# A change to a kernel

A Trainium2 kernel in Tile. Each change is traced through the code before it is run; then its result is given, and at the end why.

## The inputs

From the reference program:

~~~python
kernel_name = 'mk_conv_preact_d2_conv_nchw64_07db83'
~~~

The reference program's inputs, by name, type and shape:

~~~text
x: float32 [4, 64, 256, 256]
L0_conv_w_in: float32 [510, 64]
L0_conv_w_dw: float32 [170, 1, 3, 3]
L0_conv_fft_weight: float32 [170, 1, 1, 8, 5]
L0_conv_w_out: float32 [64, 170]
L1_conv_ln1_g: float32 [2, 64]
L1_conv_ln1_b: float32 [2, 64]
L1_conv_lam_re: float32 [2, 64]
L1_conv_lam_im: float32 [2, 64]
L1_conv_B_re: float32 [2, 64, 64]
L1_conv_B_im: float32 [2, 64, 64]
L1_conv_C_re: float32 [2, 64, 128]
L1_conv_C_im: float32 [2, 64, 128]
L1_conv_D: float32 [2, 64]
L1_conv_log_step: float32 [2, 64]
L1_conv_ln2_g: float32 [2, 64]
L1_conv_ln2_b: float32 [2, 64]
L1_conv_ff_enc: float32 [2, 64, 64]
L1_conv_ff_dec: float32 [2, 64, 64]
L1_conv_fusion_w: float32 [64, 128]
L1_conv_fusion_b: float32 [64]
~~~

## The kernel

This version passes the check below. Parts that the changes do not touch are left out, as marked.

~~~python
import math
from contextlib import ExitStack
import numpy as np
import concourse.bass as bass
import concourse.tile as tile
from concourse import mybir
from concourse._compat import with_exitstack
F32 = mybir.dt.float32
I32 = mybir.dt.int32
AF = mybir.ActivationFunctionType
ALU = mybir.AluOpType
PSUM = bass.MemoryType.PSUM
DRAM = bass.MemoryType.DRAM
C = 64
HID = 170
S = 256
P = 128
GROUPS = (64, 64, 42)
LN_EPS = 1e-5
GN_EPS = 1e-5
R0 = 8
NS0 = S // R0
R1 = 16
NS1 = S // R1
NCH = S * S // 16
SEG = 512
NSEG = NCH // SEG
def _layout(parts):
    at, n = {}, 0
    for name, width in parts:
        at[name] = (n, width)
        n += width
    return at, n
CONST_AT, CONST_N = _layout(
    [("ident", 128), ("swap", 128), ("nswap", 128), ("cen", 128), ("gm", 128), ("q2t", 128),
     ("qi2", 128), ("selt", 128), ("on2", 2), ("sgn", 1)]
)
W0_AT, W0_N = _layout([("gw", 384), ("ow", 384), ("wfr", 340), ("fwt", 170)])
PRM = ("lre", "lim", "lst", "d", "g1", "b1", "g2", "b2")
W1_AT, W1_N = _layout(
    [("bst", 64), ("bsw", 64), ("cf1", 64), ("cf2", 64), ("cb1", 64), ("cb2", 64),
     ("enc", 128), ("dec", 64), ("ft", 64)] + [(n, 1) for n in PRM] + [("fb", 1)]
)
def _constants():
    out = np.zeros((P, CONST_N), np.float64)
    def put(name, a):
        o, w = CONST_AT[name]
        out[: a.shape[0], o : o + w] = a
    eye = np.eye(P)
    swap = np.roll(eye, C, axis=0)
    put("ident", eye)
    put("swap", swap)
    put("nswap", -swap)
    put("cen", eye - np.kron(np.eye(2), np.full((C, C), 1.0 / C)))
    pair = np.kron(np.eye(C // 2), np.ones((2, 2)))
    put("gm", np.kron(np.ones((2, 2)), pair) / 4.0)
    put("on2", np.kron(np.eye(2), np.full((C, 1), 1.0 / C)))
    put("sgn", np.concatenate([-np.ones((C, 1)), np.ones((C, 1))]))
    r, c = np.meshgrid(np.arange(8), np.arange(8), indexing="ij")
    q, sel = [], []
    for k1 in range(8):
        for k2 in range(5):
            own = k1 in (0, 4) and k2 in (0, 4)
            if k2 in (0, 4) and k1 > 4:
                continue
            w = np.zeros(40)
            w[k1 * 5 + k2] += 0.5
            w[((8 - k1) % 8 if k2 in (0, 4) else k1) * 5 + k2] += 0.5
            ang = 2 * np.pi * (k1 * r + k2 * c) / 8
            q.append(np.cos(ang).ravel() / 8 * (1 if own else math.sqrt(2)))
            sel.append(w)
            if not own:
                q.append(np.sin(ang).ravel() / 8 * math.sqrt(2))
                sel.append(w)
    q, sel = np.array(q), np.array(sel)
    assert q.shape == (64, 64) and np.allclose(q @ q.T, np.eye(64))
    q = q.reshape(64, 8, 8)
    q2t = np.zeros((8, 2, 8, 2, 64))
    for pc in range(2):
        q2t[:, pc, :, pc, :] = q.transpose(1, 2, 0)
    q2t = q2t.reshape(128, 128)
    put("q2t", q2t)
    qi2 = q2t.reshape(4, 2, 16, 128).transpose(3, 1, 0, 2)
    put("qi2", qi2.reshape(128, 128))
    put("selt", np.concatenate([sel, sel]).T)
    return out.astype(np.float32)
@with_exitstack
def tile_kernel(ctx: ExitStack, tc: tile.TileContext, x, cst, w0, winp, wdwp, w1, out):
    nc = tc.nc
    nb = x.shape[0]
    def new(pool, shape, tag, bufs=None, dt=F32):
        return pool.tile(shape, dt, tag=tag, name=tag, **({} if bufs is None else {"bufs": bufs}))
    cpool = ctx.enter_context(tc.tile_pool(name="const", bufs=1))
    dpool = ctx.enter_context(tc.tile_pool(name="scratch", bufs=1, space=DRAM))
    gpool = ctx.enter_context(tc.tile_pool(name="gn", bufs=2))
    ct = new(cpool, [P, CONST_N], "ct")
    nc.sync.dma_start(out=ct, in_=cst)
    def con(name):
        o, w = CONST_AT[name]
        return ct[:, o : o + w]
    ident, swap, nswap = con("ident"), con("swap"), con("nswap")
    mhalf = new(cpool, [P, 32], "mhalf")
    nc.vector.memset(mhalf, -0.5)
    x1d = [new(dpool, [C, S, S], f"x1d{b}") for b in range(nb)]
    moments2 = [new(cpool, [P, 2], f"mv2_{b}") for b in range(nb)]
    def group_norm(mv, psum, tag, keep):
        ps = new(psum, [P, 512], tag)
        nc.tensor.matmul(ps[:, 0:1], lhsT=con("gm"), rhs=mv[:, 0:1], start=True, stop=True)
        nm = new(gpool, [P, 1], f"nm{keep}")
        nc.vector.tensor_scalar(nm, ps[:, 0:1], -1.0, None, ALU.mult)
        dev = new(gpool, [P, 1], "dev")
        nc.vector.tensor_tensor(dev, mv[:, 0:1], nm, ALU.add)
        var = new(gpool, [P, 1], "var")
        nc.vector.scalar_tensor_tensor(var, dev, dev, mv[:, 1:2], ALU.mult, ALU.add)
        ps2 = new(psum, [P, 512], tag)
        nc.tensor.matmul(ps2[:, 0:1], lhsT=con("gm"), rhs=var, start=True, stop=True)
        ve = new(gpool, [P, 1], "ve")
        nc.vector.tensor_scalar(ve, ps2[:, 0:1], GN_EPS, None, ALU.add)
        rs = new(gpool, [P, 1], f"rs{keep}")
        nc.gpsimd.tensor_tensor(rs, ve, mhalf[:, 0:1], ALU.pow)
        return nm, rs
    def normalise(o, i, nm, rs):
        nc.gpsimd.tensor_scalar(o, i, nm, rs, ALU.add, ALU.mult)
    with ExitStack() as l0:
        wp = l0.enter_context(tc.tile_pool(name="w0", bufs=1))
        ld = l0.enter_context(tc.tile_pool(name="ld0", bufs=2))
        wk = l0.enter_context(tc.tile_pool(name="wk0", bufs=2))
        pp = l0.enter_context(tc.tile_pool(name="ps0", bufs=2, space=PSUM))
        w0t = new(wp, [P, W0_N], "w0t")
        nc.sync.dma_start(out=w0t, in_=w0)
        def wt0(name):
            o, w = W0_AT[name]
            return w0t[:, o : o + w]
        gw = wt0("gw").rearrange("p (g m) -> p g m", g=3)
        ow = wt0("ow").rearrange("p (g m) -> p g m", g=3)
        sw = new(wp, [P, 18, P], "sw")
        with tc.tile_pool(name="prep0", bufs=1) as prep:
            dw = new(prep, [P, 18 * P], "dw")
            nc.sync.dma_start(out=sw.rearrange("p a b -> p (a b)"), in_=winp)
            nc.sync.dma_start(out=dw, in_=wdwp)
            nc.vector.tensor_tensor(sw.rearrange("p a b -> p (a b)"), sw.rearrange("p a b -> p (a b)"), dw, ALU.mult)
        wsp = new(wp, [P, 2, HID], "wsp")
        ps = new(pp, [P, 512], "f1", 1)
        nc.tensor.matmul(ps[:, :HID], lhsT=con("selt")[0:40, :], rhs=wt0("fwt")[0:40, :], start=True, stop=True)
        for k in range(2):
            nc.vector.tensor_copy(wsp[:, k, :], ps[:, :HID])
        def stat_chunk(b, s, stats):
            t = new(ld, [P, 4 * S], "sx", 3)
            for h in range(2):
                nc.sync.dma_start(
                    out=t[h * C : (h + 1) * C, :].rearrange("p (r w) -> p r w", r=4),
                    in_=x[b, :, h * 128 + s * 4 : h * 128 + s * 4 + 4, :],
                )
            for h in range(2):
                nc.vector.bn_stats(stats[:, 2 * s + h, :], t[:, h * 512 : (h + 1) * 512])
        out_stats = {}
        def load(b, s, nm, rs):
            if s == 0:
                out_stats[b] = new(wk, [P, 2 * NS0, 6], "stats2")
            r0 = s * R0
            er = new(ld, [P, 4, S], "er")
            pr = new(ld, [P, R0, 128], "pr")
            at = new(ld, [P, 5, S + 2], "at")
            for k in range(2):
                h = slice(k * C, (k + 1) * C)
                nc.sync.dma_start(out=pr[h], in_=x[b, :, r0 : r0 + R0, k * 128 : (k + 1) * 128])
            for k in range(2):
                h = slice(k * C, (k + 1) * C)
                lo = 1 if (s == 0 and k == 0) else 0
                hi = 4 if (s == NS0 - 1 and k == 1) else 5
                f = r0 - 1 + k + 2 * lo
                nc.sync.dma_start(out=at[h, lo:hi, 1 : S + 1], in_=x[b, :, f : f + 2 * (hi - lo) - 1 : 2, :])
                nc.sync.dma_start(out=er[h], in_=x[b, :, r0 + k : r0 + R0 : 2, :])
            pn = new(wk, [P, 8, R0, 16], "pn")
            normalise(pn, pr.rearrange("p r (j c) -> p j r c", c=16), nm, rs)
            nc.gpsimd.memset(at[:, :, 0 : S + 2 : S + 1], 0.0)
            lo, hi = (1 if s == 0 else 0), (4 if s == NS0 - 1 else 5)
            normalise(at[:, lo:hi, 1 : S + 1], at[:, lo:hi, 1 : S + 1], nm, rs)
            if s == 0:
                nc.gpsimd.memset(at[0:C, 0, 1 : S + 1], 0.0)
                normalise(at[C:P, 0, 1 : S + 1], at[C:P, 0, 1 : S + 1], nm[C:P], rs[C:P])
            if s == NS0 - 1:
                nc.gpsimd.memset(at[C:P, 4, 1 : S + 1], 0.0)
                normalise(at[0:C, 4, 1 : S + 1], at[0:C, 4, 1 : S + 1], nm[0:C], rs[0:C])
            en = new(wk, [P, 4, S], "en")
            normalise(en, er, nm, rs)
            hw = new(wk, [P, 8, 2, HID], "hw")
            return {"er": er, "at": at, "pn": pn, "en": en, "hw": hw, "b": b, "s": s, "stats2": out_stats[b]}
        def spec1(t, j):
            ps = new(pp, [P, 512], "f1", 1)
            nc.tensor.matmul(ps[:, : 2 * HID], lhsT=t["pn"][:, j].rearrange("p r c -> p (r c)"), rhs=wt0("wfr"), start=True, stop=True)
            hs = new(wk, [P, 2 * HID], "hs", 3)
            nc.scalar.copy(hs, ps[:, : 2 * HID])
            t["hs", j] = hs
        def spec2(t, j):
            ps = new(pp, [P, 512], "f2", 1)
            nc.tensor.matmul(ps[:, : 2 * HID], lhsT=con("q2t"), rhs=t.pop(("hs", j)), start=True, stop=True)
            nc.vector.tensor_tensor(
                t["hw"][:, j], ps[:, : 2 * HID].rearrange("p (k c) -> p k c", k=2), wsp, ALU.mult
            )
        def spectral(t):
            for j in range(8):
                spec1(t, j)
                if j:
                    spec2(t, j - 1)
                yield
            spec2(t, 7)
            yield
        def conv(t, half, g):
            c0 = half * 128
            ps = new(pp, [P, 4, 128], "sp")
            def tap(side, dx, first=False, last=False):
                nc.tensor.matmul(
                    ps, lhsT=sw[:, (g * 2 + side) * 3 + dx, :],
                    rhs=t["at"][:, side : side + 4, c0 + dx : c0 + dx + 128], start=first, stop=last,
                )
            tap(0, 0, first=True)
            n = GROUPS[g]
            for j in range(8):
                for o in range(2):
                    nc.tensor.matmul(
                        ps[o * C : o * C + n, :, j * 16 : (j + 1) * 16],
                        lhsT=t["hw"][:, j, half, g * C : g * C + n],
                        rhs=con("qi2")[:, o * C : (o + 1) * C].rearrange("p (m c) -> p m c", m=4),
                        start=False, stop=False,
                    )
            for side, dx in ((0, 1), (0, 2), (1, 0), (1, 1)):
                tap(side, dx)
            tap(1, 2, last=True)
            pg = new(pp, [P, 4, 128], "gate")
            nc.tensor.matmul(pg, lhsT=gw[:, g, :], rhs=t["en"][:, :, c0 : c0 + 128], start=True, stop=True)
            ge = new(wk, [P, 4, 128], "ge")
            nc.scalar.activation(ge, pg, AF.Gelu)
            fu = new(wk, [P, 4, 128], "fu")
            nc.vector.tensor_tensor(fu, ps, ge, ALU.mult)
            t["fu", half, g] = fu
        def project(t, half, g):
            if g == 0:
                t["po"] = new(pp, [P, 4, 128], "po")
            po = t["po"]
            nc.tensor.matmul(po, lhsT=ow[:, g, :], rhs=t.pop(("fu", half, g)), start=(g == 0), stop=(g == 2))
            if g < 2:
                return
            if half == 0:
                t["x1"] = new(wk, [P, 4, S], "x1")
            c0 = half * 128
            o = t["x1"][:, :, c0 : c0 + 128]
            nc.vector.tensor_tensor(o, po, t["er"][:, :, c0 : c0 + 128], ALU.add)
            nc.vector.bn_stats(t["stats2"][:, 2 * t["s"] + half, :], o)
            if half == 1:
                if t["s"] == NS0 - 1:
                    moments(moments2[t["b"]], t["stats2"])
                r0 = t["s"] * R0
                for k in range(2):
                    nc.sync.dma_start(
                        out=x1d[t["b"]][:, r0 + k : r0 + R0 : 2, :], in_=t["x1"][k * C : (k + 1) * C]
                    )
        def moments(mv, stats):
            nc.vector.bn_aggr(mv, stats.rearrange("p a b -> p (a b)"))
            return mv
        stats1 = new(wk, [P, 2 * NS0, 6], "stats1")
        for s in range(NS0):
            stat_chunk(0, s, stats1)
        norm = group_norm(moments(new(gpool, [P, 2], "mv"), stats1), pp, "gate", "1")
        cur = load(0, 0, *norm)
        for _ in spectral(cur):
            pass
        lag = None
        nxt_stats = None
        for b in range(nb):
            for s in range(NS0):
                if b + 1 < nb:
                    if s == 0:
                        nxt_stats = new(wk, [P, 2 * NS0, 6], "stats1")
                    stat_chunk(b + 1, s, nxt_stats)
                if s + 1 < NS0:
                    nxt = load(b, s + 1, *norm)
                elif b + 1 < nb:
                    norm = group_norm(moments(new(gpool, [P, 2], "mv"), nxt_stats), pp, "gate", "1")
                    nxt = load(b + 1, 0, *norm)
                else:
                    nxt = None
                steps = spectral(nxt) if nxt is not None else iter(())
                for half in range(2):
                    for g in range(3):
                        conv(cur, half, g)
                        if lag is not None:
                            project(*lag)
                        lag = (cur, half, g)
                        for _ in range(1 if g else 2):
                            next(steps, None)
                for _ in steps:
                    pass
                cur = nxt
        project(*lag)
    NA, NB = (16, 8), (33, 25)
    wda = [new(dpool, [P, NA[d] * P], f"wda{d}") for d in range(2)]
    wdb = [new(dpool, [P, NB[d] * P], f"wdb{d}") for d in range(2)]
    fxd = [new(dpool, [NS1, 2, P, 8 * S], f"fxd{b}") for b in range(nb)]
    prm = [new(cpool, [P, 9], f"prm{d}") for d in range(2)]
    decay = [new(cpool, [P, 1], f"decay{d}") for d in range(2)]
# ... lines 302 to 306 left out
    TS, TT, STT = nc.vector.tensor_scalar, nc.vector.tensor_tensor, nc.vector.scalar_tensor_tensor
    MAGIC = 12582912.0
    def par(d, name):
        k = (PRM + ("fb",)).index(name)
        return prm[d][:, k : k + 1]
    with ExitStack() as l1w:
        sp = l1w.enter_context(tc.tile_pool(name="prep1", bufs=1))
        pp = l1w.enter_context(tc.tile_pool(name="psw", bufs=4, space=PSUM))
        n_tmp = [0]
        def tmp(n=1, dt=F32):
            n_tmp[0] += 1
            return new(sp, [P, n], f"tmp{n_tmp[0]}", None, dt)
        def exp(v):
            a, n, r, p = tmp(), tmp(), tmp(), tmp()
# ... lines 321 to 337 left out
        def sincos(v):
# ... lines 339 to 342 left out
            rest = 2 * math.pi - 6.28125
            mid = float(np.float32(round(rest * 2**21) / 2**21))
            STT(r, n, -mid, r, ALU.mult, ALU.add)
            STT(r, n, -(rest - mid), r, ALU.mult, ALU.add)
# ... lines 347 to 353 left out
        def cmul(o_r, o_i, a_r, a_i, b_r, b_i):
            n = a_r.shape[-1]
            u, v = new(sp, [P, 256], "cm_u"), new(sp, [P, 256], "cm_v")
            TS(u[:, :n], a_i, b_i, None, ALU.mult)
            TS(v[:, :n], a_i, b_r, None, ALU.mult)
            STT(o_r, a_r, b_r, u[:, :n], ALU.mult, ALU.subtract)
            STT(o_i, a_r, b_i, v[:, :n], ALU.mult, ALU.add)
        def mul(a, b):
            o = tmp()
            TT(o, a, b, ALU.mult)
            return o
# ... lines 365 to 367 left out
        for d in range(2):
            wt = new(sp, [P, W1_N], "w1t")
            nc.sync.dma_start(out=wt, in_=w1[d])
            def w(name):
                o, n = W1_AT[name]
                return wt[:, o : o + n]
# ... lines 374 to 383 left out
            TT(step[d], mag, mag, ALU.mult)
            pr, pi = new(sp, [P, 17], "pr"), new(sp, [P, 17], "pi")
            nc.vector.memset(pr[:, 0:1], 1.0)
            nc.vector.memset(pi[:, 0:1], 0.0)
            nc.vector.tensor_copy(pr[:, 1:2], lbr)
            nc.vector.tensor_copy(pi[:, 1:2], lbi)
            for n in (1, 2, 4, 8):
                o = slice(n + 1, 2 * n + 1)
                cmul(pr[:, o], pi[:, o], pr[:, 1 : n + 1], pi[:, 1 : n + 1], pr[:, n : n + 1], pi[:, n : n + 1])
            nr, den, di = tmp(), mul(lre, lre), tmp()
            TS(nr, lbr, -1.0, None, ALU.add)
# ... lines 395 to 400 left out
            qr, qi = mul(qr, di), mul(qi, di)
            wr, wi = new(sp, [P, 17], "wr"), new(sp, [P, 17], "wi")
            cmul(wr, wi, pr, pi, qr, qi)
            def cols(tag):
                return new(sp, [P, 8], tag + "r"), new(sp, [P, 8], tag + "i")
            er, ei = new(sp, [P, 9], "pher"), new(sp, [P, 9], "phei")
            nc.vector.memset(er[:, 0:1], 1.0)
            nc.vector.memset(ei[:, 0:1], 0.0)
            cmul(er[:, 1:2], ei[:, 1:2], cs, sn, cs, sn)
            for n in (1, 2, 4):
                o = slice(n + 1, 2 * n + 1)
                cmul(er[:, o], ei[:, o], er[:, 1 : n + 1], ei[:, 1 : n + 1], er[:, n : n + 1], ei[:, n : n + 1])
            (e1r, e1i), (e2r, e2i), (ar, ai), (br, bi) = cols("ea"), cols("eb"), cols("ca"), cols("cb")
            cmul(e1r, e1i, er[:, 0:8], ei[:, 0:8], lbr, lbi)
            cmul(e2r, e2i, e1r, e1i, lbr, lbi)
            eneg = new(sp, [P, 8], "eneg")
            TS(eneg, ei[:, 1:9], -1.0, None, ALU.mult)
            cmul(ar, ai, er[:, 1:9], eneg, qr, qi)
            cmul(br, bi, ar, ai, lbr, lbi)
            (sr, si_), (dr, di_) = cols("su"), cols("di")
            for o, w_, op in ((sr, wr, ALU.add), (si_, wi, ALU.add), (dr, wr, ALU.subtract), (di_, wi, ALU.subtract)):
                TT(o, w_[:, 15:7:-1], w_[:, 0:8], op)
                TS(o, o, 0.5, None, ALU.mult)
# ... lines 424 to 433 left out
            ur, ui = r, i
            turns = new(sp, [P, 2, SEG], "turns")
            co, si = turns[:, 0], turns[:, 1]
            nc.vector.memset(co[:, 0:1], 1.0)
            nc.vector.memset(si[:, 0:1], 0.0)
            n = 1
            while n < SEG:
# ... lines 441 to 444 left out
                n *= 2
            TS(si, si, con("sgn"), None, ALU.mult)
            nc.sync.dma_start(out=turnd[d], in_=turns)
            su = tmp()
            TT(su, ui, con("sgn"), ALU.mult)
            TS(rot[d], ident, ur, None, ALU.mult)
            STT(rot[d], nswap, su, rot[d], ALU.mult, ALU.add)
            bsw = new(sp, [P, C], "bsw")
            TS(bsw, w("bsw"), con("sgn"), None, ALU.mult)
            u = new(sp, [P, C], "gu")
            def gmat(o, r, i):
                TS(u, w("bst"), r, None, ALU.mult)
                STT(o, bsw, i, u, ALU.mult, ALU.add)
            gx, gl = new(sp, [P, 7, C], "gx"), new(sp, [P, 7, C], "gl")
            gs, gd = new(sp, [P, 8, C], "gs"), new(sp, [P, 8, C], "gd")
            gb = new(sp, [P, 2, C], "gb")
            for j in range(7):
                gmat(gx[:, j], ar[:, j : j + 1], ai[:, j : j + 1])
# ... lines 463 to 466 left out
            for j in range(2):
                gmat(gb[:, j], wr[:, j : j + 1], wi[:, j : j + 1])
            wta = new(sp, [P, 16, P], "wta")
            wtb = new(sp, [P, 33, P], "wtb")
            def turned(o, *halves):
                ps = new(pp, [P, 512], "pw")
                for h, m in enumerate(halves):
                    nc.tensor.matmul(ps[h * C : (h + 1) * C, :P], lhsT=m, rhs=ident, start=True, stop=True)
                nc.vector.tensor_copy(o, ps[:, :P])
            for k, g in enumerate((gs, gd)):
                if d == 1:
                    for r in range(4):
                        turned(wta[:, k * 4 + r], g[:, 2 * r], g[:, 2 * r + 1])
                else:
                    for q in range(8):
                        turned(wta[:, k * 8 + q], g[:, q], g[:, q])
            nc.sync.dma_start(out=wda[d], in_=wta[:, : NA[d]].rearrange("p a b -> p (a b)"))
            for j in range(7):
                if d == 1:
                    turned(wtb[:, j], *((gl[:, j], gx[:, j]) if j < 4 else (gx[:, j], gl[:, j])))
                else:
                    turned(wtb[:, j], gl[:, j], gl[:, j])
                    turned(wtb[:, 7 + j], gx[:, j], gx[:, j])
            at_w = 7 if d == 1 else 14
            at_e = 9 if d == 1 else 17
            e0 = new(sp, [P, 2, C], "e0")
            c1, c2 = new(sp, [P, C], "c1"), new(sp, [P, C], "c2")
            for f, (n1, n2) in enumerate((("cf1", "cf2"), ("cb1", "cb2"))):
                TS(c1, w(n1), con("sgn"), -2.0, ALU.mult, ALU.mult)
                TS(c2, w(n2), -2.0, None, ALU.mult)
                def emat(o, r, i):
                    TS(u, c1, r, None, ALU.mult)
                    STT(o, c2, i, u, ALU.mult, ALU.add)
                emat(e0[:, f, :], pr[:, 0:1], pi[:, 0:1])
                for j in range(8):
                    for p, (r, i) in enumerate(((e1r, e1i), (e2r, e2i))):
                        h = 1 - p if (d == 1 and j >= 4) else p
                        emat(wtb[:, at_e + 8 * f + j, h * C : (h + 1) * C], r[:, j : j + 1], i[:, j : j + 1])
            dd = new(sp, [P, P], "dd")
            TS(dd, ident, par(d, "d"), None, ALU.mult)
            def inner(ps, hi, ho, kind):
                terms = ((0, 0), (0, 1)) if kind == 0 else ((1, kind - 1),)
                for n, (j, f) in enumerate(terms):
                    nc.tensor.matmul(
                        ps[hi * C : (hi + 1) * C, ho * C : (ho + 1) * C], lhsT=gb[:, j], rhs=e0[:, f, :],
                        start=(n == 0), stop=(n == len(terms) - 1),
                    )
# ... lines 514 to 550 left out
    stp = ctx.enter_context(tc.tile_pool(name="states", bufs=1))
# ... lines 552 to 556 left out
    def rows_of(s):
        for k in range(2):
            for hi in range(2):
                yield slice(k * C, (k + 1) * C), slice(4 * hi, 4 * hi + 4), s * R1 + 8 * hi + (k ^ hi)
    def along_columns(t, off, s):
        return t[:, off : off + NCH].rearrange("p (g q s) -> p s q g", g=16, q=16)[:, s]
    def along_rows(t, off, s, hi):
        o = off + s * S + hi * 128
        v = t[:, o : o + 128].rearrange("p (r k g) -> p k r g", r=4, k=2)
        return v[:, ::-1] if hi else v
    def variance(psv, i, sq):
        for k in range(4):
            nc.tensor.matmul(
                psv[:, (i * 4 + k) * 2 : (i * 4 + k) * 2 + 2], lhsT=sq[:, k * P : (k + 1) * P],
                rhs=con("on2"), start=True, stop=True,
            )
    def rstd(wk, psv):
        ve, r = new(wk, [P, 32], "ve"), new(wk, [P, 32], "rs")
        nc.vector.tensor_scalar(ve, psv[:, :32], LN_EPS, None, ALU.add)
        nc.gpsimd.tensor_tensor(r, ve, mhalf, ALU.pow)
        w = new(wk, [P, 32, C], "rw", 1)
        nc.vector.tensor_copy(w, r.unsqueeze(2).to_broadcast([P, 32, C]))
        return w
    def spread(ps, r, i):
        for k in range(4):
            n = (i * 4 + k) * 2
            nc.tensor.transpose(ps[:, k * P : (k + 1) * P], r[:, n : n + 2].rearrange("p a c -> p (a c)"), ident)
    def pass_a(b):
        with ExitStack() as es:
            wp = es.enter_context(tc.tile_pool(name="wa", bufs=1))
            ld = es.enter_context(tc.tile_pool(name="lda", bufs=2))
            wk = es.enter_context(tc.tile_pool(name="wka", bufs=2))
            pp = es.enter_context(tc.tile_pool(name="psa", bufs=2, space=PSUM))
# ... lines 590 to 599 left out
            def load(s):
                t = new(ld, [P, 8, S], "x")
                for h, r, row in rows_of(s):
                    nc.sync.dma_start(out=t[h, r], in_=x1d[b][:, row : row + 7 : 2, :])
                return t
# ... lines 605 to 689 left out
    def scan():
        with ExitStack() as es:
            wk = es.enter_context(tc.tile_pool(name="wks", bufs=3))
            pp = es.enter_context(tc.tile_pool(name="pss", bufs=2, space=PSUM))
            wp = es.enter_context(tc.tile_pool(name="ws", bufs=1))
# ... lines 695 to 699 left out
            def view(d, f, k):
                if f == 0:
                    return sf[d][:, 1 + k * SEG : 1 + (k + 1) * SEG]
                return sb[d][:, NCH - (k + 1) * SEG : NCH - k * SEG][:, ::-1]
            def turn(v, d, mat, tag):
                t1, t2 = new(wk, [P, SEG], f"{tag}1"), new(wk, [P, SEG], f"{tag}2")
                nc.vector.tensor_tensor(t1, v, turns[d][:, 0], ALU.mult)
                nc.gpsimd.tensor_tensor(t2, v, turns[d][:, 1], ALU.mult)
                ps = new(pp, [P, SEG], f"p{tag}")
                nc.tensor.matmul(ps, lhsT=ident, rhs=t1, start=True, stop=False)
                nc.tensor.matmul(ps, lhsT=mat, rhs=t2, start=False, stop=True)
                return ps
            todo = [(k, d, f) for k in range(NSEG) for d, f in chains]
            turned, scanned = {}, {}
            def step_scan(k, d, f):
                y = new(wk, [P, SEG], "y")
                nc.vector.tensor_tensor_scan(
                    y, decay[d].to_broadcast([P, SEG]), turned.pop((k, d, f)), init[d, f] if k else 0.0, ALU.mult, ALU.add
                )
                if k + 1 < NSEG:
                    ps = new(pp, [P, 512], "pi")
                    nc.tensor.matmul(ps[:, 0:1], lhsT=rot[d], rhs=y[:, SEG - 1 : SEG], start=True, stop=True)
                    init[d, f] = new(wk, [P, 1], f"in{d}{f}", 2)
                    nc.vector.tensor_copy(init[d, f], ps[:, 0:1])
                scanned[k, d, f] = y
            def step_back(k, d, f):
                ps = turn(scanned.pop((k, d, f)), d, nswap, "o")
                nc.scalar.copy(view(d, f, k), ps)
# ... lines 728 to 735 left out
    def pass_b(b):
        with ExitStack() as es:
            wp = es.enter_context(tc.tile_pool(name="wb", bufs=1))
            ld = es.enter_context(tc.tile_pool(name="ldb", bufs=2))
            wk = es.enter_context(tc.tile_pool(name="wkb", bufs=2))
            pp = es.enter_context(tc.tile_pool(name="psb", bufs=2, space=PSUM))
# ... lines 742 to 744 left out
            def load(s, d):
                fx = new(ld, [P, 8 * S], "fx", 3)
                nc.sync.dma_start(out=fx, in_=fxd[b][s, d])
                return fx
            def load_acc(s):
                t = new(ld, [P, 8, S], "acc", 2)
                for h, r, row in rows_of(s):
                    nc.sync.dma_start(out=t[h, r], in_=x1d[b][:, row : row + 7 : 2, :])
                return t
            def both(j, last):
                return slice(j, last + 1 - j, last - 2 * j) if 2 * j < last else slice(j, last - 1 - j, last - 2 * j)
            def carry(u):
                d, s = u["d"], u["s"]
                u["st"] = st = new(wk, [P, 8, 512], "st")
                if d == 1:
                    for f, t in enumerate((sf[1], sb[1])):
                        nc.scalar.copy(st[:, 0, f * 256 : (f + 1) * 256].rearrange("p (q g) -> p q g", q=16), along_columns(t, f, s))
                    return
                v = st[:, 0].rearrange("p (k f r g) -> p f k r g", k=2, f=2, r=8)
                for f, t in enumerate((sf[0], sb[0])):
                    for hi in range(2):
                        nc.scalar.copy(v[:, f, :, 4 * hi : 4 * hi + 4], along_rows(t, f, s, hi))
# ... lines 767 to 826 left out
            def centre(u, i):
                ps = new(pp, [P, 512], "px", 3)
                nc.tensor.matmul(ps, lhsT=con("cen"), rhs=u.pop(("xr", i)), start=True, stop=True)
                xc, sq = new(wk, [P, 512], "xc", 6), new(wk, [P, 512], "sq")
                nc.scalar.copy(xc, ps)
                nc.scalar.activation(sq, ps, AF.Square)
                u["xc", i], u["sq", i] = xc, sq
            def moment(u, i):
                if i == 0:
                    u["pv"] = new(pp, [P, 512], "pv", 1)
                variance(u["pv"], i, u.pop(("sq", i)))
                if i == 3:
                    u["r"] = rstd(wk, u["pv"])
            def scale(u, i):
                ps = new(pp, [P, 512], "px", 3)
                spread(ps, u["r"], i)
                z = new(wk, [P, 512], "z")
                nc.vector.tensor_tensor(z, u.pop(("xc", i)), ps, ALU.mult)
                u["z", i] = z
# ... lines 846 to 867 left out
            def unit(n):
                s, d = order[n]
                units.append({"s": s, "d": d, "fx": load(s, d)})
# ... lines 871 to 899 left out
def _arrays(i):
# ... lines 901 to 903 left out
    def at0(name):
        o, w = W0_AT[name]
        return w0[:, o : o + w]
    gw, ow = at0("gw").reshape(2, C, 3, 2, C), at0("ow").reshape(2, C, 3, 2, C)
    wfr = at0("wfr").reshape(2, C, 2, HID)
    winp = np.zeros((2, C, 3, 2, 3, 2, C), np.float32)
    wdwp = np.zeros((2, C, 3, 2, 3, 2, C), np.float32)
# ... lines 911 to 929 left out
    for d in range(2):
        def put(name, *halves):
            o, w = W1_AT[name]
            for h, a in enumerate(halves):
                w1[d, h * C : (h + 1) * C, o : o + w] = a
# ... lines 935 to 952 left out
def kernel(**inputs):
# ... lines 954 to 957 left out
    for name, a in _arrays(inputs).items():
        arrays[f"in_{name}_dram"] = a
        args.append(nc.dram_tensor(f"in_{name}_dram", a.shape, mybir.dt.from_np(a.dtype), kind="ExternalInput").ap())
    shape = arrays["in_x_dram"].shape
    args.append(nc.dram_tensor("out_0_dram", shape, F32, kind="ExternalOutput").ap())
# ... lines 963 to 967 left out
~~~

## The check

Each version is built for the chip and then run in the instruction-level simulator with its race detector on. The run must end, and the outputs must be finite and agree with the reference within bounds. A version can fail by a data race, a semaphore race, a deadlock, NaN or inf, wrong values, a read of memory that it has not written, or a refusal by the build. The simulator fills memory that was never written with NaN and refuses most reads of bytes that still belong to an earlier tile. Tile gives a tile its slot at its first write; tiles of one tag take their slots in the order in which the code first writes them, while other ready work may be reordered; a deadlock over slots is found when the kernel is built.

## Change 1, to the kernel above

~~~diff
--- before.py
+++ after.py
@@ -33,7 +33,7 @@
     return at, n
 CONST_AT, CONST_N = _layout(
     [("ident", 128), ("swap", 128), ("nswap", 128), ("cen", 128), ("gm", 128), ("q2t", 128),
-     ("qi2", 128), ("selt", 128), ("on2", 2), ("sgn", 1)]
+     ("qi2", 128), ("qa", 64), ("selt", 128), ("on2", 2), ("sgn", 1)]
 )
 W0_AT, W0_N = _layout([("gw", 384), ("ow", 384), ("wfr", 340), ("fwt", 170)])
 PRM = ("lre", "lim", "lst", "d", "g1", "b1", "g2", "b2")
@@ -74,13 +74,11 @@
                 sel.append(w)
     q, sel = np.array(q), np.array(sel)
     assert q.shape == (64, 64) and np.allclose(q @ q.T, np.eye(64))
-    q = q.reshape(64, 8, 8)
-    q2t = np.zeros((8, 2, 8, 2, 64))
+    put("q2t", np.kron(np.eye(2), q.T))
+    put("qa", np.concatenate([q, q]))
+    qi2 = np.zeros((2, 64, 2, 4, 2, 8))
     for pc in range(2):
-        q2t[:, pc, :, pc, :] = q.transpose(1, 2, 0)
-    q2t = q2t.reshape(128, 128)
-    put("q2t", q2t)
-    qi2 = q2t.reshape(4, 2, 16, 128).transpose(3, 1, 0, 2)
+        qi2[pc, :, :, :, pc] = q.reshape(64, 4, 2, 8).transpose(0, 2, 1, 3)
     put("qi2", qi2.reshape(128, 128))
     put("selt", np.concatenate([sel, sel]).T)
     return out.astype(np.float32)
@@ -103,8 +101,9 @@
     nc.vector.memset(mhalf, -0.5)
     x1d = [new(dpool, [C, S, S], f"x1d{b}") for b in range(nb)]
     moments2 = [new(cpool, [P, 2], f"mv2_{b}") for b in range(nb)]
-    def group_norm(mv, psum, tag, keep):
-        ps = new(psum, [P, 512], tag)
+    def group_norm(mv, psum, tag, keep, bank=(512,)):
+        ps = new(psum, [P, *bank], tag)
+        ps = ps[:, 0] if len(bank) > 1 else ps
         nc.tensor.matmul(ps[:, 0:1], lhsT=con("gm"), rhs=mv[:, 0:1], start=True, stop=True)
         nm = new(gpool, [P, 1], f"nm{keep}")
         nc.vector.tensor_scalar(nm, ps[:, 0:1], -1.0, None, ALU.mult)
@@ -112,7 +111,8 @@
         nc.vector.tensor_tensor(dev, mv[:, 0:1], nm, ALU.add)
         var = new(gpool, [P, 1], "var")
         nc.vector.scalar_tensor_tensor(var, dev, dev, mv[:, 1:2], ALU.mult, ALU.add)
-        ps2 = new(psum, [P, 512], tag)
+        ps2 = new(psum, [P, *bank], tag)
+        ps2 = ps2[:, 0] if len(bank) > 1 else ps2
         nc.tensor.matmul(ps2[:, 0:1], lhsT=con("gm"), rhs=var, start=True, stop=True)
         ve = new(gpool, [P, 1], "ve")
         nc.vector.tensor_scalar(ve, ps2[:, 0:1], GN_EPS, None, ALU.add)
@@ -125,7 +125,8 @@
         wp = l0.enter_context(tc.tile_pool(name="w0", bufs=1))
         ld = l0.enter_context(tc.tile_pool(name="ld0", bufs=2))
         wk = l0.enter_context(tc.tile_pool(name="wk0", bufs=2))
-        pp = l0.enter_context(tc.tile_pool(name="ps0", bufs=2, space=PSUM))
+        pp = l0.enter_context(tc.tile_pool(name="ps0", bufs=1, space=PSUM))
+        pt = l0.enter_context(tc.tile_pool(name="ps0t", bufs=2, space=PSUM))
         w0t = new(wp, [P, W0_N], "w0t")
         nc.sync.dma_start(out=w0t, in_=w0)
         def wt0(name):
@@ -133,17 +134,42 @@
             return w0t[:, o : o + w]
         gw = wt0("gw").rearrange("p (g m) -> p g m", g=3)
         ow = wt0("ow").rearrange("p (g m) -> p g m", g=3)
-        sw = new(wp, [P, 18, P], "sw")
+        ga, oa = new(wp, [P, P], "ga"), new(wp, [P, C], "oa")
+        for h in range(2):
+            p = slice(h * C, (h + 1) * C)
+            nc.vector.tensor_copy(ga[p].rearrange("p (g m) -> p g m", g=2), gw[p, 0:2, p])
+            nc.vector.tensor_copy(oa[p], ow[p, h, p])
+        sw = new(wp, [P, 3, 3, P], "sw")
+        xb = new(wp, [P, P], "xb")
+        taps = new(wp, [P, 9], "taps")
         with tc.tile_pool(name="prep0", bufs=1) as prep:
-            dw = new(prep, [P, 18 * P], "dw")
-            nc.sync.dma_start(out=sw.rearrange("p a b -> p (a b)"), in_=winp)
+            wi, dw = new(prep, [P, 18 * P], "wi"), new(prep, [P, 18 * P], "dw")
+            nc.sync.dma_start(out=wi, in_=winp)
             nc.sync.dma_start(out=dw, in_=wdwp)
-            nc.vector.tensor_tensor(sw.rearrange("p a b -> p (a b)"), sw.rearrange("p a b -> p (a b)"), dw, ALU.mult)
-        wsp = new(wp, [P, 2, HID], "wsp")
-        ps = new(pp, [P, 512], "f1", 1)
-        nc.tensor.matmul(ps[:, :HID], lhsT=con("selt")[0:40, :], rhs=wt0("fwt")[0:40, :], start=True, stop=True)
-        for k in range(2):
-            nc.vector.tensor_copy(wsp[:, k, :], ps[:, :HID])
+            wv, dv = (t.rearrange("p (g s x o n) -> p g s x o n", g=3, s=2, x=3, o=2) for t in (wi, dw))
+            lo, hi, every = slice(0, C), slice(C, P), slice(0, P)
+            for g in range(2):
+                for kind, p, side, o in ((0, every, 0, 0), (1, every, 1, 1), (2, lo, 1, 0), (2, hi, 0, 1)):
+                    nc.vector.tensor_tensor(
+                        sw[p, kind, :, g * C : (g + 1) * C], wv[p, g, side, :, o, :], dv[p, g, side, :, o, :], ALU.mult
+                    )
+            nc.vector.memset(xb, 0.0)
+            for o, p in enumerate((lo, hi)):
+                nc.vector.tensor_copy(xb[p, p], wv[p, 2, 0, 0, o, :])
+            wdv = wdwp.rearrange("p (g s x o n u) -> p g s x o n u", g=3, s=2, x=3, o=2, u=1)
+            for dy in range(3):
+                for dx in range(3):
+                    for k in range(2):
+                        nc.sync.dma_start(
+                            out=taps[k * C : (k + 1) * C, dy * 3 + dx : dy * 3 + dx + 1],
+                            in_=wdv[(dy % 2) * C, 2, dy // 2, dx, 0],
+                        )
+        wsp = new(wp, [P, HID], "wsp")
+        ps = new(pt, [P, 2, 512], "two")
+        nc.tensor.matmul(ps[:, 0, :HID], lhsT=con("selt")[0:40, :], rhs=wt0("fwt")[0:40, :], start=True, stop=True)
+        nc.vector.tensor_copy(wsp, ps[:, 0, :HID])
+        fr = new(pp, [P, 4, 128], "fr")
+        nc.vector.memset(fr, 0.0)
         def stat_chunk(b, s, stats):
             t = new(ld, [P, 4 * S], "sx", 3)
             for h in range(2):
@@ -153,14 +179,14 @@
                 )
             for h in range(2):
                 nc.vector.bn_stats(stats[:, 2 * s + h, :], t[:, h * 512 : (h + 1) * 512])
-        out_stats = {}
+        out_stats, last_at = {}, {}
         def load(b, s, nm, rs):
             if s == 0:
                 out_stats[b] = new(wk, [P, 2 * NS0, 6], "stats2")
             r0 = s * R0
-            er = new(ld, [P, 4, S], "er")
+            er = new(ld, [P, 4, S], "er", 3)
             pr = new(ld, [P, R0, 128], "pr")
-            at = new(ld, [P, 5, S + 2], "at")
+            at = new(ld, [P, 5, S + 2], "at", 3)
             for k in range(2):
                 h = slice(k * C, (k + 1) * C)
                 nc.sync.dma_start(out=pr[h], in_=x[b, :, r0 : r0 + R0, k * 128 : (k + 1) * 128])
@@ -171,8 +197,8 @@
                 f = r0 - 1 + k + 2 * lo
                 nc.sync.dma_start(out=at[h, lo:hi, 1 : S + 1], in_=x[b, :, f : f + 2 * (hi - lo) - 1 : 2, :])
                 nc.sync.dma_start(out=er[h], in_=x[b, :, r0 + k : r0 + R0 : 2, :])
-            pn = new(wk, [P, 8, R0, 16], "pn")
-            normalise(pn, pr.rearrange("p r (j c) -> p j r c", c=16), nm, rs)
+            pn = new(wk, [P, 16, R0, 8], "pn")
+            normalise(pn, pr.rearrange("p r (j c) -> p j r c", c=8), nm, rs)
             nc.gpsimd.memset(at[:, :, 0 : S + 2 : S + 1], 0.0)
             lo, hi = (1 if s == 0 else 0), (4 if s == NS0 - 1 else 5)
             normalise(at[:, lo:hi, 1 : S + 1], at[:, lo:hi, 1 : S + 1], nm, rs)
@@ -184,66 +210,158 @@
                 normalise(at[0:C, 4, 1 : S + 1], at[0:C, 4, 1 : S + 1], nm[0:C], rs[0:C])
             en = new(wk, [P, 4, S], "en")
             normalise(en, er, nm, rs)
-            hw = new(wk, [P, 8, 2, HID], "hw")
-            return {"er": er, "at": at, "pn": pn, "en": en, "hw": hw, "b": b, "s": s, "stats2": out_stats[b]}
-        def spec1(t, j):
-            ps = new(pp, [P, 512], "f1", 1)
-            nc.tensor.matmul(ps[:, : 2 * HID], lhsT=t["pn"][:, j].rearrange("p r c -> p (r c)"), rhs=wt0("wfr"), start=True, stop=True)
-            hs = new(wk, [P, 2 * HID], "hs", 3)
-            nc.scalar.copy(hs, ps[:, : 2 * HID])
-            t["hs", j] = hs
-        def spec2(t, j):
-            ps = new(pp, [P, 512], "f2", 1)
-            nc.tensor.matmul(ps[:, : 2 * HID], lhsT=con("q2t"), rhs=t.pop(("hs", j)), start=True, stop=True)
+            xat, xen = new(wk, [P, 5, S + 2], "xat"), new(wk, [P, 4, S + 2], "xen")
+            for t in (xat, xen):
+                nc.gpsimd.memset(t[:, :, 0 : S + 2 : S + 1], 0.0)
+            return {
+                "er": er, "at": at, "pn": pn, "en": en, "b": b, "s": s, "stats2": out_stats[b], "xat": xat, "xen": xen,
+                "hw": new(wk, [P, 2, 8, HID], "hw"),
+            }
+        TRIPLES = ((0, 3), (3, 6), (6, 8))
+        def spec1(t, i):
+            j0, j1 = TRIPLES[i]
+            ps = new(pt, [P, 2, 512], "two")
+            for j in range(j0, j1):
+                for h in range(2):
+                    p = slice(h * C, (h + 1) * C)
+                    nc.tensor.matmul(
+                        ps[:, h, (j - j0) * HID : (j - j0 + 1) * HID],
+                        lhsT=t["pn"][p, 2 * j : 2 * j + 2].rearrange("p j r c -> p (j r c)"),
+                        rhs=wt0("wfr")[p, h * HID : (h + 1) * HID], start=True, stop=True,
+                    )
+            n = (j1 - j0) * HID
+            hs = new(wk, [P, 2, 3 * HID], "hs")
+            nc.scalar.copy(hs[:, :, :n], ps[:, :, :n])
+            t["hs", i] = hs
+        def spec2(t, i):
+            j0, j1 = TRIPLES[i]
+            n = (j1 - j0) * HID
+            hs = t.pop(("hs", i))
+            ps = new(pt, [P, 2, 512], "two")
+            for h in range(2):
+                nc.tensor.matmul(ps[:, h, :n], lhsT=con("q2t"), rhs=hs[:, h, :n], start=True, stop=True)
+            for h in range(2):
+                nc.vector.tensor_tensor(
+                    t["hw"][:, h, j0:j1], ps[:, h, :n].rearrange("p (j c) -> p j c", c=HID),
+                    wsp.unsqueeze(1).to_broadcast([P, j1 - j0, HID]), ALU.mult,
+                )
+        def inputs_b(t, name, src, lo):
+            ps = new(pt, [P, 2, 512], "two").rearrange("p q (r c) -> p (q r) c", c=S)
+            for i in range(2):
+                nc.tensor.matmul(ps[:, 2 * i : 2 * i + 2], lhsT=xb, rhs=src[:, 2 * i : 2 * i + 2], start=True, stop=True)
+            nc.scalar.copy(t[name][:, lo : lo + 4, 1 : S + 1], ps)
+        def pairs_b(t):
+            b, s = t["b"], t["s"]
+            if s == 0:
+                ps = new(pt, [P, 2, 512], "two").rearrange("p q (r c) -> p (q r) c", c=S)
+                nc.tensor.matmul(ps[:, 0], lhsT=xb, rhs=t["at"][:, 0, 1 : S + 1], start=True, stop=True)
+                nc.scalar.copy(t["xat"][:, 0, 1 : S + 1], ps[:, 0])
+            else:
+                nc.scalar.copy(t["xat"][:, 0], last_at[b][:, 4])
+            inputs_b(t, "xat", t["at"][:, 1:5, 1 : S + 1], 1)
+            last_at[b] = t["xat"]
+        def conv_a(t, half):
+            c0 = half * 128
+            pg = new(pt, [P, 2, 512], "two")
+            for k in range(2):
+                p = slice(k * C, (k + 1) * C)
+                nc.tensor.matmul(pg[:, k], lhsT=ga[p], rhs=t["en"][p, :, c0 : c0 + 128], start=True, stop=True)
+            ge = new(wk, [P, 2, 8, 64], "ge")
+            for k in range(2):
+                nc.scalar.activation(
+                    ge[:, :, k::2].rearrange("p q m c -> p m q c"), pg[:, k].rearrange("p (m q c) -> p m q c", m=4, q=2), AF.Gelu
+                )
+            ps = new(pp, [P, 2, 8, 64], "sp")
+            pv = ps.rearrange("p q (m k) c -> p q k m c", k=2)
+            def pairs(dx):
+                for k in range(2):
+                    for q in range(2):
+                        c = c0 + q * 64 + dx
+                        nc.tensor.matmul(
+                            pv[:, q, k], lhsT=sw[:, k, dx, :], rhs=t["at"][:, k : k + 4, c : c + 64],
+                            start=(dx == 0 and k == 0), stop=False,
+                        )
+            def halves(turn):
+                ins = []
+                for dx in range(3):
+                    for k in range(2):
+                        p, q = slice(k * C, (k + 1) * C), k ^ turn
+                        c = c0 + q * 64 + dx
+                        ins.append(nc.tensor.matmul(
+                            pv[:, q, k], lhsT=sw[p, 2, dx, :], rhs=t["at"][p, 1 - k : 5 - k, c : c + 64],
+                            start=False, stop=False,
+                        ))
+                for jj in range(4):
+                    for pc in range(2):
+                        p, q = slice(pc * C, (pc + 1) * C), pc ^ turn
+                        ins.append(nc.tensor.matmul(
+                            ps[:, q, :, jj * 16 + pc * 8 : jj * 16 + pc * 8 + 8], lhsT=t["hw"][p, half, jj + 4 * q, 0:128],
+                            rhs=con("qa")[p].rearrange("p (r c) -> p r c", r=8), start=False, stop=(turn == 1 and jj == 3),
+                        ))
+                return ins
+            def after(later, earlier):
+                for l in later:
+                    for e in earlier:
+                        tc.add_manual_dep(
+                            l.ins, e.ins.name, mybir.DependencyInfo(mybir.DependencyClass.Sync, mybir.DependencyReason.DATA),
+                            reason="banks change hands",
+                        )
+            pairs(0)
+            first = halves(0)
+            seen = nc.gpsimd.memset(new(wk, [P, 1], "seen"), 0.0)
+            after([seen], first[-2:])
+            pairs(1)
+            pairs(2)
+            second = halves(1)
+            after(second[:2], [seen])
+            fu = new(wk, [P, 2, 8, 64], "fu", 3)
             nc.vector.tensor_tensor(
-                t["hw"][:, j], ps[:, : 2 * HID].rearrange("p (k c) -> p k c", k=2), wsp, ALU.mult
+                fu.rearrange("p q r c -> p (q r c)"), ps.rearrange("p q r c -> p (q r c)"), ge, ALU.mult
             )
-        def spectral(t):
-            for j in range(8):
-                spec1(t, j)
-                if j:
-                    spec2(t, j - 1)
-                yield
-            spec2(t, 7)
-            yield
-        def conv(t, half, g):
-            c0 = half * 128
-            ps = new(pp, [P, 4, 128], "sp")
-            def tap(side, dx, first=False, last=False):
-                nc.tensor.matmul(
-                    ps, lhsT=sw[:, (g * 2 + side) * 3 + dx, :],
-                    rhs=t["at"][:, side : side + 4, c0 + dx : c0 + dx + 128], start=first, stop=last,
-                )
-            tap(0, 0, first=True)
-            n = GROUPS[g]
+            t["fu", half] = fu
+        def inverse_b(t, half):
+            if half == 0:
+                t["acc"] = new(wk, [P, 4, S], "acc", 1)
+            n = HID - 128
             for j in range(8):
                 for o in range(2):
                     nc.tensor.matmul(
-                        ps[o * C : o * C + n, :, j * 16 : (j + 1) * 16],
-                        lhsT=t["hw"][:, j, half, g * C : g * C + n],
+                        fr[o * C : o * C + n, :, j * 16 : (j + 1) * 16], lhsT=t["hw"][:, half, j, 128:HID],
                         rhs=con("qi2")[:, o * C : (o + 1) * C].rearrange("p (m c) -> p m c", m=4),
-                        start=False, stop=False,
+                        start=True, stop=True,
                     )
-            for side, dx in ((0, 1), (0, 2), (1, 0), (1, 1)):
-                tap(side, dx)
-            tap(1, 2, last=True)
-            pg = new(pp, [P, 4, 128], "gate")
-            nc.tensor.matmul(pg, lhsT=gw[:, g, :], rhs=t["en"][:, :, c0 : c0 + 128], start=True, stop=True)
-            ge = new(wk, [P, 4, 128], "ge")
-            nc.scalar.activation(ge, pg, AF.Gelu)
-            fu = new(wk, [P, 4, 128], "fu")
-            nc.vector.tensor_tensor(fu, ps, ge, ALU.mult)
-            t["fu", half, g] = fu
-        def project(t, half, g):
-            if g == 0:
-                t["po"] = new(pp, [P, 4, 128], "po")
-            po = t["po"]
-            nc.tensor.matmul(po, lhsT=ow[:, g, :], rhs=t.pop(("fu", half, g)), start=(g == 0), stop=(g == 2))
-            if g < 2:
-                return
+            c0 = half * 128
+            nc.vector.scalar_tensor_tensor(
+                t["acc"][:, :, c0 : c0 + 128], t["xat"][:, 0:4, c0 : c0 + 128], taps[:, 0:1], fr, ALU.mult, ALU.add
+            )
+        def gate_b(t):
+            ps = new(pt, [P, 2, 512], "two").rearrange("p q (r c) -> p (q r) c", c=S)
+            for i in range(2):
+                nc.tensor.matmul(ps[:, 2 * i : 2 * i + 2], lhsT=gw[:, 2, :], rhs=t["en"][:, 2 * i : 2 * i + 2, :], start=True, stop=True)
+            t["geb"] = new(wk, [P, 4, S], "geb")
+            nc.scalar.activation(t["geb"], ps, AF.Gelu)
+        def tap_b(t, k):
+            dy, dx = k // 3, k % 3
+            src = (t["xat"][:, 0:4], t["xen"], t["xat"][:, 1:5])[dy]
+            nc.vector.scalar_tensor_tensor(
+                t["acc"], src[:, :, dx : dx + S], taps[:, k : k + 1], t["acc"], ALU.mult, ALU.add
+            )
+        def fuse_b(t):
+            t["fub"] = new(wk, [P, 4, S], "fub", 1)
+            nc.vector.tensor_tensor(t["fub"], t["acc"], t["geb"], ALU.mult)
+        def project(t, half):
+            po = new(pp, [P, 4, 128], "po")
+            c0 = half * 128
+            nc.tensor.matmul(po, lhsT=ow[:, 2, :], rhs=t["fub"][:, :, c0 : c0 + 128], start=True, stop=False)
+            fu = t.pop(("fu", half)).rearrange("p q (m k) c -> p q k m c", k=2)
+            for q in range(2):
+                for k in range(2):
+                    nc.tensor.matmul(
+                        po[k * C : (k + 1) * C, :, q * 64 : (q + 1) * 64], lhsT=oa, rhs=fu[:, q, k],
+                        start=False, stop=(q == 1),
+                    )
             if half == 0:
                 t["x1"] = new(wk, [P, 4, S], "x1")
-            c0 = half * 128
             o = t["x1"][:, :, c0 : c0 + 128]
             nc.vector.tensor_tensor(o, po, t["er"][:, :, c0 : c0 + 128], ALU.add)
             nc.vector.bn_stats(t["stats2"][:, 2 * t["s"] + half, :], o)
@@ -258,14 +376,32 @@
         def moments(mv, stats):
             nc.vector.bn_aggr(mv, stats.rearrange("p a b -> p (a b)"))
             return mv
+        def norm_of(stats):
+            return group_norm(moments(new(gpool, [P, 2], "mv"), stats), pt, "two", "1", (2, 512))
+        def prepare(t):
+            spec1(t, 0)
+            yield
+            pairs_b(t)
+            spec2(t, 0)
+            yield
+            spec1(t, 1)
+            yield
+            inputs_b(t, "xen", t["en"], 0)
+            spec2(t, 1)
+            yield
+            spec1(t, 2)
+            gate_b(t)
+            yield
+            spec2(t, 2)
+            yield
         stats1 = new(wk, [P, 2 * NS0, 6], "stats1")
         for s in range(NS0):
             stat_chunk(0, s, stats1)
-        norm = group_norm(moments(new(gpool, [P, 2], "mv"), stats1), pp, "gate", "1")
+        norm = norm_of(stats1)
         cur = load(0, 0, *norm)
-        for _ in spectral(cur):
+        for _ in prepare(cur):
             pass
-        lag = None
+        prev = None
         nxt_stats = None
         for b in range(nb):
             for s in range(NS0):
@@ -276,23 +412,35 @@
                 if s + 1 < NS0:
                     nxt = load(b, s + 1, *norm)
                 elif b + 1 < nb:
-                    norm = group_norm(moments(new(gpool, [P, 2], "mv"), nxt_stats), pp, "gate", "1")
+                    norm = norm_of(nxt_stats)
                     nxt = load(b + 1, 0, *norm)
                 else:
                     nxt = None
-                steps = spectral(nxt) if nxt is not None else iter(())
-                for half in range(2):
-                    for g in range(3):
-                        conv(cur, half, g)
-                        if lag is not None:
-                            project(*lag)
-                        lag = (cur, half, g)
-                        for _ in range(1 if g else 2):
-                            next(steps, None)
+                steps = prepare(nxt) if nxt is not None else iter(())
+                inverse_b(cur, 0)
+                conv_a(cur, 0)
+                next(steps, None)
+                next(steps, None)
+                inverse_b(cur, 1)
+                for k in (1, 2, 3, 4):
+                    tap_b(cur, k)
+                if prev is not None:
+                    project(prev, 0)
+                next(steps, None)
+                conv_a(cur, 1)
+                for k in (5, 6):
+                    tap_b(cur, k)
+                next(steps, None)
+                if prev is not None:
+                    project(prev, 1)
+                for k in (7, 8):
+                    tap_b(cur, k)
+                fuse_b(cur)
                 for _ in steps:
                     pass
-                cur = nxt
-        project(*lag)
+                prev, cur = cur, nxt
+        for half in range(2):
+            project(prev, half)
     NA, NB = (16, 8), (33, 25)
     wda = [new(dpool, [P, NA[d] * P], f"wda{d}") for d in range(2)]
     wdb = [new(dpool, [P, NB[d] * P], f"wdb{d}") for d in range(2)]
~~~

### Trace

1. Hunks in order.
- Constants: adds `qa` [128,64], rebuilds `q2t` as a block diagonal and `qi2`.
- `group_norm`: gains `bank`, and uses `ps[:, 0]` of a [P,2,512] tile.
- Pools: `pp` goes to bufs=1; new PSUM pool `pt` with bufs=2.
- Weights: new `ga`, `oa`, `xb`, `taps`; `sw` becomes [P,3,3,P]; `prep` holds `wi` and `dw`; `wsp` is [P,170]; PSUM tile `fr` is zeroed once.
- `load`: `er` and `at` get 3 slots; `pn` is [P,16,8,8]; new `xat`, `xen`; `hw` is [P,2,8,170].
- New `spec1`, `spec2`, `inputs_b`, `pairs_b`, `conv_a`, `inverse_b`, `gate_b`, `tap_b`, `fuse_b`, `project`; tags `two`, `sp`, `po`, `hs`, `ge`, `seen`, `fu`, `acc`, `geb`, `fub`.
- Main loop: new order, `project` lags one strip.

2. PSUM banks. `two` takes 2 banks × 2 slots = 4. `fr` takes 1, `sp` [P,2,8,64] fp32 = 4 KiB takes 2, `po` takes 1. The total is 8 of 8.

3. SBUF in bytes per partition.
- `cpool`: `ct` 1091×4 = 4364, small tiles on the printed lines about 500. `gpool` is under 1000.
- `wp`: `w0t` 5112, `ga` 512, `oa` 256, `sw` 4608, `xb` 512, `taps` 36, `wsp` 680 = 11716.
- `ld`: `sx` 12288, `er` 12288, `pr` 8192, `at` 3×5160 = 15480; 48248 in all.
- `wk`: `stats1` and `stats2` 6144, `pn` 8192, `en` 8192, `xat` 10320, `xen` 8256, `hw` 21760, `hs` 8160, `ge` 8192, `fu` 12288, `acc` 4096, `geb` 8192, `fub` 4096, `x1` 8192, `seen` 8; 116088.
- `prep`: 18432.
The sum is about 200,300 bytes before padding, against about 208 KiB = 212,992. Some lines of layer 1 setup are left out. The margin holds.

4. Slots. Can a tag starve? At strip s, `load(s+1)` writes `er` while `prev` (s-1) awaits `project`: three live, `bufs` 3. `xat(s+1)` is memset while `xat(s)` is live, and `xat(s-1)` was last read by `tap_b` in trip s-1 and by `pairs_b(s)`, also in trip s-1: two slots suffice. `acc` (1 slot) is freed by `fuse_b` at the end of its trip. `fub` (1 slot) of s-1 is read by both `project(prev, ·)` calls, which precede `fuse_b(cur)`. `fu`: (s-1,0), (s-1,1), (s,0) are live; `conv_a(cur, 1)` follows `project(prev, 0)`, which frees one. `geb(s+1)` is written with `geb(s)` live: two. No cycle forms.

5. First reads. `hs[:, :, :n]` is written and read with the same n (510, 510, 340). `xat[:, 0]` comes from a matmul at s=0, otherwise from `last_at[b][:, 4]`, set after the copy; row 4 of strip s-1 is image row r0-1 (low half) and r0 (high half), which equals row 0 of strip s. Border columns are memset in `load`. `fr` partitions 42..63 and 106..127 are never matmul targets, and `nc.vector.memset(fr, 0.0)` writes them. `sw` kind 2 is written for `lo` and `hi`, both g. `acc` gets both halves from `inverse_b` before `tap_b(cur, 1)`. Every read has a writer. The contents of `winp`, `wdwp` rest on lines of `_arrays` that are left out.

6. Accumulation in `sp`. `pairs(0)` sets `start` for k=0 with q=0 and q=1, one per bank. The Trainium skill, "PSUM — Partial Sum Buffer", states that a start clears the written-bits of the whole bank and that a later matmul without it overwrites where bits are clear. So k=1 (odd rows, disjoint columns) overwrites, and all later matmuls add. In `project` the first matmul covers all of `po` with `start=True`, and the `oa` matmuls add.

7. Tap geometry. `at[lo, i]` is row r0-1+2i, `at[hi, i]` is row r0+2i. Output row r0+2m needs lo m, hi m (kind 0, `at[:, 0:4]`) and lo m+1 (`at[p, 1:5]`, k=0). Row r0+2m+1 needs lo m+1, hi m+1 (kind 1, `at[:, 1:5]`) and hi m (`at[p, 0:4]`, k=1). Both match `1 - k : 5 - k`. Across turns 0 and 1, `q = k ^ turn` covers each (q, k) once. The patch index `jj + 4 * q` with columns `jj*16 + pc*8` matches `pn` patches 2j, 2j+1.

8. Row tiles and banks. The same PSUM page warns that two TensorE writes from different row tiles into one bank × quadrant collide, and that software must synchronise them; Tile gives two TensorE instructions queue order only. In `spec1`, `ps[:, h]` pairs row half h with bank h. In `conv_a`, `pg[:, k]` does likewise. In `halves(0)` rows 0..63 write bank 0 and rows 64..127 bank 1; `halves(1)` swaps them. The swap needs an order.

9. Does the order exist? `after([seen], first[-2:])` makes the GpSimd memset wait on the last two matmuls of `halves(0)`, one per row tile. `after(second[:2], [seen])` holds the first matmul of each row tile in `halves(1)`. The Trainium skill, "TensorE: Matmul & The Clock Gate", states that matmuls start and end in program order, so completion of `first[-2:]` covers the earlier twelve, provided the scheduler keeps traced order. Writes in one bank of a tile are ordered: all six taps per turn chain by dx, and the `qa` matmuls at jj=0..2, which touch other columns than jj=3, keep traced order too. They overlap the tap regions, since pc=0 columns include even rows written by the k=0 tap. In `halves(1)`, later taps follow `second[:2]` on their regions, and `qa` matmuls follow those taps. In `halves(0)`, jj=0..2 of one `pc` write the same bank of `sp` as its jj=3 and are traced earlier, so Tile's queue order issues them first. The gate closes the swap.

10. Across calls. `sp` has one slot; the next `conv_a` writes it after `tensor_tensor(fu, ps, ge)` releases it, which follows all of `halves(1)`. A reused `two` slot is likewise ordered through its ScalarE or VectorE reader. Half-row matmuls next to full-row `pairs` in one bank share array rows; the Trainium skill does not say that such a pair collides.

11. Engine legality. `seen` is SBUF, legal for GpSimd. `inverse_b` and the `fu` multiply each take one PSUM tensor input. All two-input VectorE operations in `prep` use the same partition slice `p`. Matmul outputs stay within 512 columns: 510 in `spec2`, 2×256 in `inputs_b`. Output partitions start at 0 or 64. `inverse_b` uses `start=True, stop=True` with nothing accumulating, and data survives a bit clear. The `taps` loads are strided single-element DMAs of 64 elements into [64,1], with a unit last dimension `u`. The `fu` multiply passes `ge` as a 4-D tile beside flattened operands, 1024 contiguous elements each in the same order; how the builder treats that is unseen.

12. Group-2 taps. `taps` reads `wdv[(dy % 2) * C, 2, dy // 2, dx, 0]`: dy=0 is low/side 0, dy=1 high/side 0, dy=2 low/side 1, all for o=0, the same map as step 7. `tap_b` sources are `xat[:, 0:4]` (row above), `xen`, `xat[:, 1:5]` (row below), for both parities.

13. Forecast. No fault is certain on the printed lines. The riskiest new access is the bank swap in `halves(1)`, closed by `after(second[:2], [seen])`. A bank conflict ranks first among the possible faults, a builder refusal on operand shapes or space second. The version is expected to pass.

Verdict before the run: it passes the check (chance of passing: 62 in 100).

### Result

The version passed the check. It also gave the right result on a Trainium2 chip.

## Why change 1 passed

A near version failed with a data race:

~~~text
PsumBankConflict: PSUM bank conflict (core 0): PE WRITE(sp_450) and the earlier PE WRITE(sp_450) both use PSUM bank 2, partitions 0-31, and nothing orders them: the earlier instruction is PE instruction #68 and engine PE is only synchronized with PE instructions through #41. PSUM collision: two Tensor Engine matmuls from different row tiles (stationary operands at SBUF partitions 64 and 0, tiling mode 64x128) write the same PSUM bank quadrant (partitions 0-127 and 0-127) without ordering. The PE array runs different row tiles of one tiling mode concurrently; on trn2 this is NRT error 1004 (PSUM_COLLISION) at 4 or more fp32 columns per matmul and silently wrong sums at 1-2 columns.
[cut]
~~~

From that version to this one:

~~~diff
--- before.py
+++ after.py
@@ -282,5 +282,4 @@
                             start=(dx == 0 and k == 0), stop=False,
                         )
-            done = []
             def halves(turn):
                 ins = []
@@ -300,16 +299,20 @@
                             rhs=con("qa")[p].rearrange("p (r c) -> p r c", r=8), start=False, stop=(turn == 1 and jj == 3),
                         ))
-                for a in done:
-                    for i in ins[:2]:
+                return ins
+            def after(later, earlier):
+                for l in later:
+                    for e in earlier:
                         tc.add_manual_dep(
-                            i.ins, a.ins.name, mybir.DependencyInfo(mybir.DependencyClass.Sync, mybir.DependencyReason.DATA),
+                            l.ins, e.ins.name, mybir.DependencyInfo(mybir.DependencyClass.Sync, mybir.DependencyReason.DATA),
                             reason="banks change hands",
                         )
-                done[:] = ins[-2:]
             pairs(0)
-            halves(0)
+            first = halves(0)
+            seen = nc.gpsimd.memset(new(wk, [P, 1], "seen"), 0.0)
+            after([seen], first[-2:])
             pairs(1)
             pairs(2)
-            halves(1)
+            second = halves(1)
+            after(second[:2], [seen])
             fu = new(wk, [P, 2, 8, 64], "fu", 3)
             nc.vector.tensor_tensor(
~~~

The risk is the bank swap in `conv_a`. `halves(0)` sends SBUF rows 0..63 to `ps[:, 0]` and rows 64..127 to `ps[:, 1]`; `q = k ^ turn` exchanges them in `halves(1)`. The deciding rule comes from the Trainium skill, "PSUM — Partial Sum Buffer", and the message agrees: different row tiles run concurrently, and writes to one bank quadrant need software ordering.

The near version drew `add_manual_dep` edges directly from `ins[:2]` to `done`, matmul to matmul. The message shows that no completion wait came of them: PE was "only synchronized with PE instructions through #41", the earlier write to `sp_450` was #68, with stationary operands at partitions 64 and 0. The pair is one matmul of `halves(1)` and one of `halves(0)`: only these write `sp` from half of the rows, and within one turn each bank is written from one half only.

The passing version routes the edge through another engine. `after([seen], first[-2:])` makes the GpSimd memset wait for the last matmul of each row tile; `after(second[:2], [seen])` makes the first swapped taps wait for it. The skill page "TensorE: Matmul & The Clock Gate" states that matmuls start and end in program order, which extends the gate to the other 12 of each turn's 14. Placing `pairs(1)` and `pairs(2)` between the turns was not enough alone: the near version has them too. The chip run was also right.

The trace in hindsight. Step 9 decided it. It did not say why the edge passes through GpSimd; the near run shows direct edges gave no wait.

Step 9 is loose in "all six taps per turn chain by dx": each turn has two regions `pv[:, q, k]`, so two chains of three. Step 4 errs on `geb`: `gate_b(nxt)` comes in the fifth part of `prepare`, which the loop runs after `fuse_b(cur)` has read `geb(s)`, so in code order one is live at a time; the two slots suffice all the same. Step 3's itemised tiles recount to 198,848 bytes.

Steps 3, 5 and 12 rested partly on left-out lines (`_arrays`, layer 1 tiles). The result settles these, the `ge` shape doubt of step 11, and step 10's half-row beside full-row doubt for the checker; the chip run gave right values.

To carry over. When a change lets matmuls from different row tiles of one tiling mode write the same PSUM bank quadrant in turn, check that a completion wait or an explicit drain separates the turns. Here a manual edge between two matmuls did not give one, and a relay through a GpSimd instruction did.
